# A change to a kernel

A Trainium2 kernel in Tile for eight cores. Each change is traced through the code before it is run; then its result is given, and at the end why.

## The reference

~~~python
import numpy as np
import jax
import jax.numpy as jnp
def _softmax(x, axis=-1):
    return jax.nn.softmax(x, axis=axis)
def _gelu(x):
    return jax.nn.gelu(x, approximate=True)
def _silu(x):
    return jax.nn.silu(x)
def _sigmoid(x):
    return jax.nn.sigmoid(x)
def _layernorm(x, axis=-1, eps=1e-05):
    m = jnp.mean(x, axis=axis, keepdims=True)
    v = jnp.var(x, axis=axis, keepdims=True)
    return (x - m) / jnp.sqrt(v + eps)
def _scatter_add(tgt, idx, src, axis=0):
    return tgt.at[idx].add(src)
def _segment_sum(src, seg, n):
    return jax.ops.segment_sum(src, seg, n)
kernel_name = 'mk_adj_preln_d1_adj_r2_0ad647'
def setup_float32(seed: int=0):
    np.random.seed(seed)
    _w = jnp.asarray
    def _rec_inputs():
        import jax
        import jax.numpy as jnp
        _gk = jax.random.key(0)
        x = 7.22e-05 + 1 * jax.random.normal(jax.random.fold_in(_gk, 1), (64, 128, 1024), jnp.float32)
        _a = jax.random.bernoulli(jax.random.fold_in(_gk, 2), 0.0625, (128, 128))
        _a = jnp.logical_or(_a, jnp.swapaxes(_a, -1, -2))
        _a = jnp.logical_or(_a, jnp.eye(128, dtype=bool))
        _af = _a.astype(jnp.float32)
        _af = _af * jax.random.uniform(jax.random.fold_in(_gk, 3), (128, 128), jnp.float32, 0.05, 0.27663)
        adj = _af
        return (x, adj)
    x, adj = _rec_inputs()
    def _L0_gnn_setup():
        import jax, jax.numpy as jnp
        import numpy as np
        N, B, T = (1024, 16, 128)
        key = jax.random.key(0)
        k1, k2, k3, k4 = jax.random.split(key, 4)
        x = jax.random.normal(k1, (B, T, N), dtype=jnp.float32)
        weight = jax.random.normal(k2, (T, T), dtype=jnp.float32) * (1.0 / np.sqrt(T))
        bias = jax.random.normal(k3, (T,), dtype=jnp.float32) * 0.01
        u = jax.random.uniform(k4, (N * N, 2), dtype=jnp.float32, minval=1e-06, maxval=1.0 - 1e-06)
        gumbel = -jnp.log(-jnp.log(u))
        return {'x': x, 'weight': weight, 'bias': bias, 'gumbel': gumbel}
    _L0_gnn_all = _L0_gnn_setup()
    _L0_gnn_in = {k: v for k, v in _L0_gnn_all.items() if k in ('bias', 'gumbel')}
    del _L0_gnn_all
    return {'x': x, 'adj': adj, 'L0_gnn_bias': _L0_gnn_in['bias'], 'L0_gnn_gumbel': _L0_gnn_in['gumbel']}
def reference_float32(x, adj, L0_gnn_bias, L0_gnn_gumbel):
    import jax
    import jax.numpy as jnp
    def _L0_gnn_ref(x, weight, bias, gumbel):
        import jax, jax.numpy as jnp
        import numpy as np
        N, B, T = (1024, 16, 128)
        xp = jnp.transpose(x, (2, 0, 1))
        n = xp.shape[0]
        xs = jax.lax.stop_gradient(xp)
        x_avg = xs.mean(axis=1)
        x_norm = x_avg / jnp.maximum(jnp.linalg.norm(x_avg, axis=-1, keepdims=True), 1e-12)
        sim = (x_norm @ x_norm.T + 1.0) * 0.5
        sim_flat = sim.reshape(-1)
        score0 = sim_flat + gumbel[:, 0]
        score1 = 1.0 - sim_flat + gumbel[:, 1]
        adj = (score0 > score1).astype(xp.dtype).reshape(n, n)
        adj_sym = jnp.clip(adj + adj.T, 0.0, 1.0)
        nmask = jnp.clip(adj_sym + jnp.eye(n, dtype=xp.dtype), 0.0, 1.0)
        common = nmask @ nmask.T
        max_common = common.max()
        valid = adj_sym * (common > 1.0).astype(xp.dtype) > 0
        struct = jnp.where(valid, common / max_common * common, 0.0)
        W = adj * struct
        deg = W.sum(axis=0)
        dinv = jnp.where(deg > 0, deg ** (-0.5), 0.0)
        Wn = dinv[:, None] * W * dinv[None, :]
        xw = jnp.einsum('nbt,to->nbo', xp, weight)
        out = jnp.einsum('sd,sbt->dbt', Wn, xw) + bias
        return jnp.transpose(out, (1, 2, 0))
    h = jnp.maximum(_layernorm(x, axis=-1), 0.0)
    x = x + _L0_gnn_ref(h, adj, L0_gnn_bias, L0_gnn_gumbel)
    return x
_drawn_inputs = setup_float32
def setup_float32(seed=0):
    import zlib
    import numpy as np
    out = dict(_drawn_inputs(seed))
    spreads = {}
    factors = {'L0_gnn_bias': 8.0, 'L0_gnn_gumbel': 12.466}
    for name, (base, spread) in spreads.items():
        noise = np.random.default_rng([zlib.crc32(name.encode()), seed]).standard_normal(out[name].shape)
        drawn = base * np.exp(spread * noise) if base else spread * noise
        out[name] = jnp.asarray(drawn.astype(out[name].dtype))
    for name, factor in factors.items():
        out[name] = (out[name] * factor).astype(out[name].dtype)
    return out
def setup_inputs():
    return {k: jnp.asarray(v).astype(jnp.bfloat16) for k, v in setup_float32(0).items()}
def reference(**inputs):
    out = reference_float32(**{k: v.astype(jnp.float32) for k, v in inputs.items()})
    return jax.tree.map(lambda v: v.astype(jnp.bfloat16), out)
~~~

## The kernel

This version passes the check below.

~~~python
import numpy as np
import concourse.bass as bass
from concourse import mybir
from concourse.libnrt import get_dma_mask_from_physical, logical_to_physical_core_id, PhysicalAddress
GROUPS = [list(range(8))]
ACT = mybir.ActivationFunctionType
ALU = mybir.AluOpType
ET = mybir.EngineType
BF = mybir.dt.bfloat16
F32 = mybir.dt.float32
FP16 = mybir.dt.float16
PACK = 2048.0
ROUND = 1.5 * 2.0 ** 23
EPS = 1e-5
LN_SCALE = float(2.0 ** 40)
def input_shard_spec():
    return {}
def _core(arm, r):
    return PhysicalAddress.from_phys(logical_to_physical_core_id(arm.logical - arm.logical % 8 + r))
def _engines(mask):
    return bin(mask).count("1")
def _after(tc, inst, dep):
    tc.add_manual_dep(inst.ins, dep.ins.name,
                      mybir.DependencyInfo(mybir.DependencyClass.Sync, mybir.DependencyReason.DATA), reason="order")
def kernel(tc, ins, outs):
    nc = tc.nc
    x, adj, bias, gum = ins["x"], ins["adj"], ins["L0_gnn_bias"], ins["L0_gnn_gumbel"]
    out = outs[0]
    V, S, G, T = nc.vector, nc.scalar, nc.gpsimd, nc.tensor
    ptab = np.arange(128)
    consts = np.zeros((128, 128 + 16 + 8), np.float32)
    consts[:, :128] = np.eye(128)
    consts[ptab, 128 + ptab % 16] = 1.0
    consts[ptab, 144 + ptab // 16] = 1.0
    ctab = nc.inline_tensor(consts)
    pid_s = nc.sync.partition_id()
    gview = gum[:, :].rearrange("(h r e j) two -> h r e (j two)", h=2, r=8, e=64, j=1024)
    def gather(cc, pieces, between=None):
        for arm in tc.SwitchCoreId([ET.Pool], n=128):
            rank = arm.logical % 8
            to = _core(arm, 0)
            if rank != 0:
                mask = get_dma_mask_from_physical(arm.pa.phys, to.phys)
                for i, (src, dst, sem) in enumerate(pieces):
                    if between and i == 6:
                        between()
                    cc.remote_dma(dst[:, rank - 1, :], src, remote_sem=sem,
                                  pid=to.pnc, routing_id=to.rid, dma_engine_mask=mask)
            else:
                cc.wait_entry_barrier(synchronizes=[])
                if between:
                    between()
                n = sum(_engines(get_dma_mask_from_physical(_core(arm, r).phys, arm.pa.phys)) for r in range(1, 8))
                for src, dst, sem in pieces:
                    cc.wait_inc(sem, n, acquire=[dst])
            if between:
                cc.wait_inc(cc.sems[19], nc.gpsimd.remote_dma_broadcast_local_sem_inc, acquire_for_writing=[wps[2][:]],
                            block_collective=True)
    keep = tc.alloc_tile_pool(name="keep", bufs=1)
    ps = tc.alloc_tile_pool(name="ps", bufs=1, space=bass.MemoryType.PSUM)
    xb = keep.tile([128, 8, 1024], BF, name="xb")
    xw = keep.tile([128, 8, 1024], BF, name="xw")
    y = [[None if h == 0 and b < 2 else keep.tile([128, 512], BF, name=f"y{h}_{b}") for b in range(8)] for h in range(2)]
    wall0 = keep.tile([128, 2, 8, 256], BF, name="wall0")
    wall1 = keep.tile([128, 8, 512], BF, name="wall1")
    wps = [keep.tile([128, n, 64], BF, name=f"wp{k}") for k, n in enumerate((4, 4, 8))]
    hb = keep.tile([128, 8, 1024], BF, name="hb")
    wt = keep.tile([128, 128], BF, name="wt")
    wb = keep.tile([128, 8, 128], BF, name="wb")
    w = keep.tile([128, 8, 128], BF, name="w")
    ones = keep.tile([128, 128], BF, name="ones")
    fill = keep.tile([128, 512], BF, name="fill")
    sto = keep.tile([128, 8, 2], F32, name="sto")
    tiny = keep.tile([128, 1], F32, name="tiny")
    lg = keep.tile([128, 129], F32, name="lg")
    dgr = keep.tile([128, 129], F32, name="dgr")
    dinv_all = keep.tile([128, 8], F32, name="dinv_all")
    dcols = keep.tile([128, 8, 1], F32, name="dcols")
    dcn = keep.tile([128, 1], F32, name="dcn")
    bias_f = keep.tile([128, 1], F32, name="bias_f")
    yq = [[keep.tile([128, 256], BF, name=f"yq{b}{k}") for k in range(2)] for b in range(2)]
    bank = lambda n=512: ps.tile([128, n], F32, tag="bank", bufs=7, name="bank")
    pair = lambda: [bank(), bank()]
    with tc.sbuf_pool(name="early", bufs=1) as early:
        mm = early.tile([128, 1024], BF, name="mm")
        c2 = early.tile([128, 1024], BF, name="c2")
        c1 = early.tile([128, 512], FP16, name="c1")
        minus = early.tile([128, 128], FP16, name="minus")
        bcol = early.tile([128, 1], BF, name="bcol")
        xt = early.tile([128, 8, 1024], BF, name="xt")
        ct = early.tile([128, 152], F32, name="ct")
        grow = early.tile([128, 1024, 2], BF, name="grow")
        gcol = early.tile([128, 2, 8, 64, 2], BF, name="gcol")
        xa = early.tile([128, 1024], BF, name="xa")
        sta = early.tile([128, 64, 2], F32, name="sta")
        xs = [early.tile([128, 2, 8, 64], FP16, name=f"nma{k}") for k in range(4)]
        junk = ps.tile([128, 512], F32, tag="junk", bufs=1, name="junk")
        S.preload_act_table_set("natural_log_exp_and_others")
        gv2 = gum[:, :].rearrange("(c p h r e) two -> h r p c (e two)", c=8, p=128, h=2, r=8, e=64)
        for arm in tc.SwitchCoreId([ET.SP], n=128):
            r = arm.logical % 8
            for bo in range(8):
                nc.sync.dma_start(out=xt[:, bo, :], in_=x[8 * bo:8 * bo + 8, 16 * r:16 * r + 16, :])
                if bo == 3:
                    nc.sync.dma_start(out=ct[:], in_=ctab[:, :])
            for h in range(2):
                nc.sync.dma_start(out=grow[64 * h:64 * h + 64, :, :],
                                  in_=gview[h, r, :, :].rearrange("e (j two) -> e j two", two=2))
            for h in range(2):
                nc.sync.dma_start(out=gcol[:, h, :, :, :].rearrange("p c e two -> p c (e two)"), in_=gv2[h, r, :, :, :])
            nc.sync.dma_start(out=wt[:], in_=adj[:, :])
            nc.sync.dma_start(out=bcol[:], in_=bias.rearrange("(p a) -> p a", a=1))
        xbl = [nc.sync.dma_start(out=xb[:, 2 * q:2 * q + 2, :],
                                 in_=x[bass.ds(pid_s * 8 + 2 * q, 2), :, :].rearrange("b t n -> t b n"))
               for q in range(4)]
        ident = ct[:, 0:128]
        sel = ct[:, 128:144]
        msk = ct[:, 144:152]
        G.memset(ones[:], 1.0)
        G.memset(fill[:], 1.0)
        epsc = early.tile([128, 1], F32, name="epsc")
        G.memset(epsc[:], EPS)
        lnb = early.tile([128, 2], F32, name="lnb")
        G.memset(lnb[:, 0:1], float(0.5 * np.log(LN_SCALE)))
        G.memset(lnb[:, 1:2], float(-0.5 * np.log(LN_SCALE)))
        G.memset(tiny[:], 1e-18)
        floor = early.tile([128, 1], F32, name="floor")
        G.memset(floor[:], LN_SCALE * 1e-32)
        sel64 = early.tile([128, 16], F32, name="sel64")
        negi = early.tile([128, 1, 128], F32, name="negi")
        with tc.collective(replica_groups=GROUPS, sems=24,
                           shared_outs=[xa[:], sta[:], *[t[:] for t in xs], dcols[:], wall0[:]]) as cc, \
                tc.manual_schedule(engines={ET.PE, ET.Activation, ET.DVE, ET.Pool}):
            def busy(n, rhs):
                for _ in range(n):
                    T.matmul(junk[:], lhsT=ones[:], rhs=rhs, start=True, stop=True)
            nmr = early.tile([128, 8, 2], F32, name="nmr")
            var = early.tile([128, 8], F32, name="var")
            lnv = early.tile([128, 8], F32, name="lnv")
            selr = early.tile([128, 8, 16], BF, name="selr")
            drow = early.tile([128, 1024], F32, name="drow")
            dcol = early.tile([128, 8, 128], F32, name="dcol")
            dmin = early.tile([128, 8, 128], F32, name="dmin")
            pav = pair()
            hs = {}
            def total(bo):
                scv = early.tile([128, 1024], BF, name="scv", bufs=2)
                V.tensor_scalar(out=scv[:], in0=xt[:, bo, :], scalar1=-1.0 / 1024, scalar2=0.0,
                                op0=ALU.mult, op1=ALU.add, accum_out=nmr[:, bo, 0:1])
                scr = early.tile([128, 1024], BF, name="scr", bufs=2)
                S.activation(scr[:], xt[:, bo, :], ACT.Square, bias=nmr[:, bo, 0:1], accum_out=var[:, bo:bo + 1])
            def total_shifted(bo):
                x0 = xt[:, bo, 0:1]
                scr = early.tile([128, 1024], BF, name="scr", bufs=2)
                raw = early.tile([128, 2], F32, name="raw", bufs=2)
                S.activation(scr[:], xt[:, bo, :], ACT.Square, scale=-1.0, bias=x0, accum_out=raw[:, 0:1])
                scv = early.tile([128, 1024], BF, name="scv", bufs=2)
                V.tensor_scalar(out=scv[:], in0=xt[:, bo, :], scalar1=-1.0 / 1024, scalar2=0.0,
                                op0=ALU.mult, op1=ALU.add, accum_out=nmr[:, bo, 0:1])
                off = early.tile([128, 2], F32, name="off", bufs=2)
                G.tensor_tensor(out=off[:, 0:1], in0=nmr[:, bo, 0:1], in1=x0, op=ALU.add)
                G.tensor_tensor(out=off[:, 1:2], in0=off[:, 0:1], in1=off[:, 0:1], op=ALU.mult)
                G.tensor_scalar(out=var[:, bo:bo + 1], in0=off[:, 1:2], scalar1=-1024.0, scalar2=raw[:, 0:1], op0=ALU.mult, op1=ALU.add)
            def relu(bo, E=V):
                hs[bo] = early.tile([128, 1024], BF, name="h0", bufs=8)
                E.tensor_scalar(out=hs[bo][:], in0=xt[:, bo, :], scalar1=nmr[:, bo, 0:1], scalar2=0.0,
                                op0=ALU.add, op1=ALU.max)
            def rstd(a, z):
                S.activation(lnv[:, a:z], var[:, a:z], ACT.Ln, scale=1.0 / 1024, bias=epsc[:])
                S.activation(nmr[:, a:z, 1], lnv[:, a:z], ACT.Exp, scale=-0.5)
            def select(bo, E):
                if E is S:
                    S.mul(selr[:, bo, :], sel64[:], nmr[:, bo, 1:2])
                else:
                    E.tensor_scalar(out=selr[:, bo, :], in0=sel64[:], scalar1=nmr[:, bo, 1:2], scalar2=1.0,
                                    op0=ALU.mult, op1=ALU.mult)
            def average(bo):
                for q in range(2):
                    T.matmul(pav[q][0:16, :], lhsT=selr[:, bo, :],
                             rhs=hs[bo][:, 512 * q:512 * q + 512],
                             start=(bo == 0), stop=(bo == 7))
            def stats(bo):
                st6 = early.tile([128, 2, 6], F32, name="st6", bufs=2)
                for q in range(2):
                    V.bn_stats(out=st6[:, q, :], in_=xt[:, bo, 512 * q:512 * q + 512])
                ag = early.tile([128, 2], F32, name="ag", bufs=2)
                V.bn_aggr(out=ag[:], in_=st6[:].rearrange("p a b -> p (a b)"))
                V.tensor_scalar(out=nmr[:, bo, 0:1], in0=ag[:, 0:1], scalar1=-1.0, scalar2=None, op0=ALU.mult)
                V.tensor_scalar(out=var[:, bo:bo + 1], in0=ag[:, 1:2], scalar1=1024.0, scalar2=None, op0=ALU.mult)
            busy(8, fill[:])
            pid_v = nc.vector.partition_id()
            total_shifted(0)
            total_shifted(1)
            G.tensor_scalar(out=sel64[:], in0=sel, scalar1=1.0 / 64, scalar2=1.0, op0=ALU.mult, op1=ALU.mult)
            G.tensor_scalar(out=negi[:, 0, :], in0=ident, scalar1=-1e30, scalar2=1.0, op0=ALU.mult, op1=ALU.mult)
            G.tensor_scalar(out=minus[:], in0=ident, scalar1=1.0 / PACK - 1.0, scalar2=1.0, op0=ALU.mult, op1=ALU.mult)
            relu(0)
            busy(2, hs[0][:, 0:512])
            total(2)
            relu(1)
            busy(3, hs[1][:, 0:512])
            total(3)
            relu(2)
            busy(2, hs[2][:, 0:512])
            rstd(0, 4)
            total(4)
            relu(3)
            for bo in range(4):
                select(bo, G)
                average(bo)
            total(5)
            relu(4)
            rstd(4, 6)
            total(6)
            relu(5)
            stats(7)
            busy(1, fill[:])
            for bo in (4, 5):
                select(bo, V)
                average(bo)
            relu(6)
            relu(7)
            rstd(6, 8)
            for bo in (6, 7):
                select(bo, V)
                average(bo)
            for q in range(4):
                sl = slice(256 * q, 256 * q + 256)
                G.tensor_tensor(out=drow[:, sl], in0=grow[:, sl, 1], in1=grow[:, sl, 0], op=ALU.subtract)
            def thresholds(E, q, n):
                E.tensor_tensor(out=dcol[:, q:q + n].rearrange("p c (h e) -> p h c e", h=2), in0=gcol[:, :, q:q + n, :, 1],
                                in1=gcol[:, :, q:q + n, :, 0], op=ALU.subtract)
            for q in range(4):
                thresholds(G, q, 1)
            dro = drow[:].rearrange("p (h r e) -> p h r e", h=2, r=8)[:, :, bass.ds(pid_v, 1), :]
            V.tensor_tensor(out=dro, in0=dro, in1=negi[:].rearrange("p a (h e) -> p h a e", h=2), op=ALU.add)
            thresholds(V, 4, 2)
            thresholds(V, 6, 2)
            dT = pair()
            for c in range(8):
                T.transpose(out=dT[c // 4][:, 128 * (c % 4):128 * (c % 4) + 128], in_=drow[:, 128 * c:128 * c + 128], identity=ident)
            pay = early.tile([16, 1024], BF, name="pay")
            V.tensor_copy(out=pay[:, 0:512], in_=pav[0][0:16, :])
            evac = S.copy(pay[:, 512:1024], pav[1][0:16, :])
            for q in (1, 2):
                _after(tc, xbl[q], evac)
            inc = cc.remote_dma_broadcast_einops(xa[:], pay[:], remote_sem=cc.sems[0], repeat="R p f -> S (R p) f")
            cc.wait_inc(cc.sems[0], inc, acquire=[xa[:]])
            dTv = [t[:].rearrange("p (c d) -> p c d", c=4) for t in dT]
            strhs = early.tile([128, 8, 8, 2], F32, name="strhs")
            for k in range(2):
                V.tensor_tensor(out=strhs[:, :, :, k], in0=nmr[:, :, k].unsqueeze(2).to_broadcast([128, 8, 8]),
                                in1=msk.unsqueeze(1).to_broadcast([128, 8, 8]), op=ALU.mult)
            pst = bank(128)
            T.matmul(pst[0:16, :], lhsT=sel, rhs=strhs[:].rearrange("p a b c -> p (a b c)"), start=True, stop=True)
            pays = early.tile([16, 64, 2], F32, name="pays")
            S.copy(pays[:].rearrange("p a b -> p (a b)"), pst[0:16, :])
            inc = cc.remote_dma_broadcast_einops(sta[:], pays[:], remote_sem=cc.sems[1], repeat="R p b k -> S (R p) b k")
            cc.wait_inc(cc.sems[1], inc, acquire=[sta[:]])
            def minimum(c, n):
                V.tensor_tensor(out=dmin[:, c:c + n], in0=dTv[c // 4][:, c % 4:c % 4 + n], in1=dcol[:, c:c + n], op=ALU.min)
            minimum(0, 4)
            busy(3, fill[:])
            xo = early.tile([128, 128], BF, name="xo")
            own = xa[:].rearrange("p (h r e) -> p h r e", h=2, r=8)[:, :, bass.ds(pid_v, 1), :]
            view = lambda t: t[:].rearrange("p (h a e) -> p h a e", h=2, a=1)
            sqo = early.tile([128, 128], BF, name="sqo")
            V.tensor_tensor(out=view(sqo), in0=own, in1=own, op=ALU.mult)
            sq = early.tile([128, 1024], BF, name="sq")
            xah = [slice(0, 512), slice(512, 1024)]
            V.tensor_tensor(out=sq[:, xah[0]], in0=xa[:, xah[0]], in1=xa[:, xah[0]], op=ALU.mult)
            V.tensor_copy(out=view(xo), in_=own)
            V.tensor_tensor(out=sq[:, xah[1]], in0=xa[:, xah[1]], in1=xa[:, xah[1]], op=ALU.mult)
            pn, pnc = bank(128), [bank(4), bank(4)]
            T.matmul(pn[:], lhsT=ones[:], rhs=sqo[:], start=True, stop=True)
            rn = early.tile([128, 8], F32, name="rn")
            nj = early.tile([128, 128], F32, name="nj")
            S.activation(nj[:], pn[:], ACT.Ln, scale=LN_SCALE, bias=floor[:])
            def squares(h):
                for c in range(4):
                    T.matmul(pnc[h][:, c:c + 1], lhsT=sq[:, 512 * h + 128 * c:512 * h + 128 * c + 128], rhs=ones[:, 0:1],
                             start=True, stop=True)
            def inverse(h):
                r = rn[:, 4 * h:4 * h + 4]
                V.tensor_scalar(out=r, in0=pnc[h][:], scalar1=1e-24, scalar2=None, op0=ALU.max)
                S.activation(r, r, ACT.Ln, scale=LN_SCALE)
                S.activation(r, r, ACT.Exp, scale=-0.5, bias=lnb[:, 0:1])
            squares(0)
            squares(1)
            busy(2, fill[:])
            S.activation(nj[:], nj[:], ACT.Exp, scale=-0.5, bias=lnb[:, 0:1])
            inverse(0)
            xd = early.tile([128, 128], BF, name="xd")
            minimum(4, 2)
            V.scalar_tensor_tensor(out=xd[:], in0=nj[:], scalar=1e12, in1=xo[:], op0=ALU.min, op1=ALU.mult)
            inverse(1)
            minimum(6, 2)
            pc = [bank(256), bank(384), bank(384)]
            pcc = lambda c: pc[(c + 1) // 3][:, 128 * max(c if c < 2 else (c - 2) % 3, 0):][:, 0:128]
            nm = early.tile([128, 8, 128], FP16, name="nm")
            nms = early.tile([128, 8, 128], FP16, name="nms")
            pk = early.tile([128, 8, 64], FP16, name="pk")
            am = early.tile([128, 8, 128], BF, name="am")
            for c in range(8):
                T.matmul(pcc(c), lhsT=xa[:, 128 * c:128 * c + 128], rhs=xd[:], start=True, stop=True)
            def hidden_s(b):
                S.activation(hb[:, b, :], xb[:, b, :], ACT.Relu, bias=sto[:, b, 0:1])
            def mask(c):
                V.scalar_tensor_tensor(out=nm[:, c, :], in0=pcc(c), scalar=rn[:, c:c + 1],
                                       in1=dmin[:, c, :], op0=ALU.mult, op1=ALU.is_gt)
            def send(k):
                cs = slice(2 * k, 2 * k + 2)
                V.scalar_tensor_tensor(out=pk[:, cs, :], in0=nm[:, cs, 0:64], scalar=PACK - 1,
                                       in1=nm[:, cs, 64:128], op0=ALU.mult, op1=ALU.add)
                inc = cc.remote_dma_broadcast_einops(xs[k][:], pk[:, cs, :], remote_sem=cc.sems[2 + k], repeat="R p c f -> S p c R f")
                cc.wait_inc(cc.sems[2 + k], inc, acquire=[xs[k][:]])
                S.mul(nms[:, cs, :], nm[:, cs, :], 1.0 / PACK)
            mask(0)
            mask(1)
            mask(2)
            send(0)
            mask(3)
            mask(4)
            send(1)
            V.tensor_copy(out=sto[:], in_=sta[:, bass.ds(pid_v * 8, 8), :])
            hidden_s(0)
            mask(5)
            mask(6)
            send(2)
            mask(7)
            send(3)
            hidden_s(1)
            busy(9, fill[:])
            amf = am[:].rearrange("p c d -> p (c d)")
            wf = w[:].rearrange("p c d -> p (c d)")
            for b in range(8):
                lastw = G.tensor_scalar(out=wb[:, b, :], in0=wt[:], scalar1=sto[:, b, 1:2], scalar2=1.0,
                                        op0=ALU.mult, op1=ALU.mult)
            tc.hold_ready_signals(GROUPS, lastw.ins, stream="land")
            def hidden(b):
                V.tensor_scalar(out=hb[:, b, :], in0=xb[:, b, :], scalar1=sto[:, b, 0:1], scalar2=0.0, op0=ALU.add, op1=ALU.max)
            hidden_s(2)
            G.tensor_copy(out=bias_f[:], in_=bcol[:])
            for c in range(8):
                i = V.scalar_tensor_tensor(out=am[:, c, :], in0=pcc(c), scalar=rn[:, c:c + 1],
                                           in1=dcol[:, c, :], op0=ALU.mult, op1=ALU.is_gt)
                if c == 3:
                    _after(tc, xbl[3], i)
            pcm, pch = bank(), bank()
            def hw(b):
                px = pair()
                for c in range(8):
                    T.matmul(px[c // 4][:, 128 * (c % 4):128 * (c % 4) + 128], lhsT=hb[:, b, 128 * c:128 * c + 128], rhs=wb[:, b, :], start=True, stop=True)
                return px
            def hw_out(b, px):
                for q in range(2):
                    S.copy(xw[:, 4 * q:4 * q + 4, 128 * b:128 * b + 128], px[q][:].rearrange("p (c o) -> p c o", c=4))
            def common(k, p):
                for c in range(2):
                    for q in range(4):
                        T.matmul(p[:, 128 * q:128 * q + 128], lhsT=xs[k][:, c, 2 * q:2 * q + 2, :].rearrange("p r e -> p (r e)"),
                                 rhs=nms[:, 2 * k + c, :], start=(k == 0 and c == 0 and q == 0), stop=(p is pcm and k == 3 and c == 1 and q == 3))
            common(0, pcm)
            common(0, pch)
            for k in (1, 2, 3):
                common(k, pcm)
            for k in (1, 2, 3):
                common(k, pch)
            lo, hi = slice(0, 512), slice(512, 1024)
            V.tensor_scalar(out=c1[:], in0=pcm[:], scalar1=ROUND, scalar2=ROUND, op0=ALU.add, op1=ALU.subtract)
            T.matmul(pch[:], lhsT=minus[:], rhs=c1[:], start=False, stop=True)
            px0 = hw(0)
            S.square(c2[:, lo], c1[:])
            S.activation(c2[:, hi], pch[:], ACT.Square, scale=PACK)
            V.scalar_tensor_tensor(out=mm[:, lo], in0=c1[:], scalar=1.0, in1=amf[:, lo], op0=ALU.is_gt, op1=ALU.mult)
            V.tensor_tensor(out=wf[:, lo], in0=mm[:, lo], in1=c2[:, lo], op=ALU.mult)
            V.scalar_tensor_tensor(out=mm[:, hi], in0=pch[:], scalar=1.5 / PACK, in1=amf[:, hi], op0=ALU.is_gt, op1=ALU.mult)
            V.tensor_tensor(out=wf[:, hi], in0=mm[:, hi], in1=c2[:, hi], op=ALU.mult)
            pdg = bank(129)
            hw_out(0, px0)
            px1 = hw(1)
            busy(1, fill[:])
            for c in range(8):
                T.matmul(pdg[:, 0:128], lhsT=ones[:], rhs=w[:, c, :], start=(c == 0), stop=False)
                T.matmul(pdg[:, 128:129], lhsT=w[:, c, :], rhs=ones[:, 0:1], start=False, stop=(c == 7))
            S.activation(lg[:], pdg[:], ACT.Ln, bias=tiny[:])
            S.activation(dgr[:], lg[:], ACT.Exp, scale=-0.5)
            for b in (3, 4, 5):
                hidden(b)
            V.scalar_tensor_tensor(out=dcn[:], in0=pdg[:, 128:129], scalar=0.0, in1=dgr[:, 128:129], op0=ALU.is_gt, op1=ALU.mult)
            inc = cc.remote_dma_broadcast_einops(dcols[:], dcn[:], remote_sem=cc.sems[23], repeat="R p h -> S p R h")
            cc.wait_inc(cc.sems[23], inc, acquire=[dcols[:]])
            def wnorm(k, c0, c1, e0):
                V.tensor_tensor(out=wps[k][:], in0=w[:, c0:c1, e0:e0 + 64],
                                in1=dgr[:, e0:e0 + 64].unsqueeze(1).to_broadcast([128, c1 - c0, 64]), op=ALU.mult)
            def weights(k):
                wnorm(k, 4 * k, 4 * k + 4, 0)
                inc = cc.remote_dma_broadcast_einops(wall0[:, k], wps[k][:].rearrange("p c e -> p (c e)"),
                                                     remote_sem=cc.sems[21 + k], repeat="R p f -> S p R f")
                cc.wait_inc(cc.sems[21 + k], inc, acquire=[wall0[:, k]])
            weights(0)
            weights(1)
            w0 = wall0[:].rearrange("p k d (c e) -> p k c d e", c=4)
            w1 = wall1[:].rearrange("p d (c e) -> p c d e", c=8)
            def scale(b, cs=range(8)):
                for c in cs:
                    V.tensor_scalar(out=xw[:, c, 128 * b:128 * b + 128], in0=xw[:, c, 128 * b:128 * b + 128],
                                    scalar1=dinv_all[:, c:c + 1], scalar2=None, op0=ALU.mult)
            def scale_s(b):
                for c in range(8):
                    S.mul(xw[:, c, 128 * b:128 * b + 128], xw[:, c, 128 * b:128 * b + 128], dinv_all[:, c:c + 1])
            def first(b, po0, p0, cs):
                for c in cs:
                    for q in p0:
                        last = T.matmul(po0[q][:], lhsT=xw[:, c, 128 * b:128 * b + 128], rhs=w0[:, c // 4, c % 4, 4 * q:4 * q + 4],
                                 start=(c == 0), stop=(c == 7))
                return last
            def halves(b, po0):
                for q in range(2):
                    V.scalar_tensor_tensor(out=yq[b][q][:], in0=po0[q][:], scalar=bias_f[:], in1=xb[:, b, 256 * q:256 * q + 256],
                                           op0=ALU.add, op1=ALU.add)
            hw_out(1, px1)
            for b in (2, 3):
                hw_out(b, hw(b))
            for half in range(2):
                for h in range(2):
                    V.tensor_copy(out=dinv_all[64 * half:64 * half + 64, 4 * h:4 * h + 4],
                                  in_=dcols[64 * h:64 * h + 64].rearrange("p (q two) a -> p two (q a)", two=2)[:, half, :])
            scale(0)
            wnorm(2, 0, 8, 64)
            scale(1)
            busy(4, fill[:])
            hw_out(4, hw(4))
            po0, po1 = [bank(256), bank(256)], [bank(256), bank(256)]
            first(0, po0, (0, 1), range(4))
            busy(1, fill[:])
            first(0, po0, (0,), range(4, 8))
            first(0, po0, (1,), range(4, 8))
            first(1, po1, (0,), range(8))
            lastp = first(1, po1, (1,), range(8))
            halves(0, po0)
            scale(2)
            halves(1, po1)
            hidden(6)
            hidden(7)
            scale_s(3)
    with tc.sbuf_pool(name="landp", bufs=1) as lp:
        pieces = [(h, b) for h in range(2) for b in range(8)][2:]
        land = {p: lp.tile([128, 7, 512], BF, name="land%d_%d" % p) for p in [(0, 0), (0, 1)] + pieces}
        with tc.collective(replica_groups=GROUPS, sems=20, stream="land",
                           shared_outs=[wall1[:], *[t[:] for t in land.values()]]) as cc:
            def product(h, b):
                po = bank()
                for c in range(8):
                    i = T.matmul(po[:], lhsT=xw[:, c, 128 * b:128 * b + 128],
                                 rhs=w1[:, c] if h else w0[:, c // 4, c % 4], start=(c == 0), stop=(c == 7))
                    if c == 0 and h == 0:
                        tc.add_manual_dep(i.ins, lastp.ins.name, mybir.DependencyInfo(
                            mybir.DependencyClass.NoSync, mybir.DependencyReason.DATA), reason="order")
                V.scalar_tensor_tensor(out=y[h][b][:], in0=po[:], scalar=bias_f[:],
                                       in1=xb[:, b, 512 * h:512 * h + 512], op0=ALU.add, op1=ALU.add)
            sent = [(yq[b][q][:], land[0, b][:, :, 256 * q:256 * q + 256], cc.sems[14 + 2 * b + q]) for b in range(2) for q in range(2)]
            sent += [(y[h][b][:], land[h, b][:], cc.sems[i]) for i, (h, b) in enumerate(pieces)]
            with tc.manual_schedule(engines={ET.PE, ET.Activation, ET.DVE}):
                for b in range(2, 8):
                    product(0, b)
                    if b in (3, 4, 5):
                        hw_out(b + 2, hw(b + 2))
                    if 2 <= b < 6:
                        scale(b + 2)
            def second_half():
                cc.remote_dma_broadcast_einops(wall1[:], wps[2][:].rearrange("p c e -> p (c e)"),
                                               remote_sem=cc.sems[18], local_sem=cc.sems[19], repeat="R p f -> S p R f")
            gather(cc, sent[:10], second_half)
            cc.wait_inc(cc.sems[18], 16, acquire=[wall1[:]])
            with tc.manual_schedule(engines={ET.PE, ET.Activation, ET.DVE}):
                for b in range(8):
                    product(1, b)
            gather(cc, sent[10:])
        ov = out.rearrange("(r b) o n -> b o r n", b=8)
        for arm in tc.SwitchCoreId([ET.SP], n=128):
            if arm.logical % 8 == 0:
                def own(h, b):
                    nc.sync.dma_start(out=out[b, :, 512 * h:512 * h + 512], in_=y[h][b][:])
                def rest(h, b, a=0, z=512):
                    nc.sync.dma_start(out=ov[b, :, 1:8, 512 * h + a:512 * h + z], in_=land[h, b][:, :, a:z])
                def own_q(b, q):
                    nc.sync.dma_start(out=out[b, :, 256 * q:256 * q + 256], in_=yq[b][q][:])
                own_q(0, 0)
                own_q(0, 1)
                rest(0, 0, 0, 256)
                own_q(1, 0)
                own_q(1, 1)
                rest(0, 0, 256, 512)
                own(0, 2)
                rest(0, 1, 0, 256)
                rest(0, 1, 256, 512)
                for i, p in enumerate(pieces):
                    if i + 1 < len(pieces):
                        own(*pieces[i + 1])
                    rest(*p)
    ps.release()
    keep.release()
~~~

## The check

Each version is built for the chip and then run in the instruction-level simulator with its race detector on. The run must end, and the outputs must be finite and agree with the reference within bounds. A version can fail by a data race, a semaphore race, a deadlock, NaN or inf, wrong values, a read of memory that it has not written, or a refusal by the build. The simulator fills memory that was never written with NaN and refuses most reads of bytes that still belong to an earlier tile. Tile gives a tile its slot at its first write; tiles of one tag take their slots in the order in which the code first writes them, while other ready work may be reordered; a deadlock over slots is found when the kernel is built.

## Change 1, to the kernel above

~~~diff
--- before.py
+++ after.py
@@ -54,7 +54,7 @@
                 for src, dst, sem in pieces:
                     cc.wait_inc(sem, n, acquire=[dst])
             if between:
-                cc.wait_inc(cc.sems[19], nc.gpsimd.remote_dma_broadcast_local_sem_inc, acquire_for_writing=[wps[2][:]],
+                cc.wait_inc(cc.sems[19], nc.gpsimd.remote_dma_broadcast_local_sem_inc, acquire_for_writing=[w[:]],
                             block_collective=True)
     keep = tc.alloc_tile_pool(name="keep", bufs=1)
     ps = tc.alloc_tile_pool(name="ps", bufs=1, space=bass.MemoryType.PSUM)
@@ -63,7 +63,11 @@
     y = [[None if h == 0 and b < 2 else keep.tile([128, 512], BF, name=f"y{h}_{b}") for b in range(8)] for h in range(2)]
     wall0 = keep.tile([128, 2, 8, 256], BF, name="wall0")
     wall1 = keep.tile([128, 8, 512], BF, name="wall1")
-    wps = [keep.tile([128, n, 64], BF, name=f"wp{k}") for k, n in enumerate((4, 4, 8))]
+    dd = keep.tile([128, 1024], F32, name="dd")
+    drow2 = keep.tile([2, 2, 8, 64], BF, name="drow2")
+    hi2 = keep.tile([2, 128], BF, name="hi2")
+    pay2 = keep.tile([2, 128], BF, name="pay2")
+    negm = keep.tile([128, 1], F32, name="negm")
     hb = keep.tile([128, 8, 1024], BF, name="hb")
     wt = keep.tile([128, 128], BF, name="wt")
     wb = keep.tile([128, 8, 128], BF, name="wb")
@@ -128,8 +132,8 @@
         G.memset(floor[:], LN_SCALE * 1e-32)
         sel64 = early.tile([128, 16], F32, name="sel64")
         negi = early.tile([128, 1, 128], F32, name="negi")
-        with tc.collective(replica_groups=GROUPS, sems=24,
-                           shared_outs=[xa[:], sta[:], *[t[:] for t in xs], dcols[:], wall0[:]]) as cc, \
+        with tc.collective(replica_groups=GROUPS, sems=25,
+                           shared_outs=[xa[:], sta[:], *[t[:] for t in xs], dcols[:], drow2[:], wall0[:]]) as cc, \
                 tc.manual_schedule(engines={ET.PE, ET.Activation, ET.DVE, ET.Pool}):
             def busy(n, rhs):
                 for _ in range(n):
@@ -193,10 +197,11 @@
             total_shifted(1)
             G.tensor_scalar(out=sel64[:], in0=sel, scalar1=1.0 / 64, scalar2=1.0, op0=ALU.mult, op1=ALU.mult)
             G.tensor_scalar(out=negi[:, 0, :], in0=ident, scalar1=-1e30, scalar2=1.0, op0=ALU.mult, op1=ALU.mult)
+            G.tensor_scalar(out=negm[:], in0=ct[:, 1:2], scalar1=-1.0, scalar2=1.0, op0=ALU.mult, op1=ALU.mult)
             G.tensor_scalar(out=minus[:], in0=ident, scalar1=1.0 / PACK - 1.0, scalar2=1.0, op0=ALU.mult, op1=ALU.mult)
+            total(2)
             relu(0)
             busy(2, hs[0][:, 0:512])
-            total(2)
             relu(1)
             busy(3, hs[1][:, 0:512])
             total(3)
@@ -367,6 +372,10 @@
             for k in (1, 2, 3):
                 common(k, pch)
             lo, hi = slice(0, 512), slice(512, 1024)
+            def weights(k):
+                inc = cc.remote_dma_broadcast_einops(wall0[:, k].rearrange("p d (c e) -> p d c e", c=4), w[:, 4 * k:4 * k + 4, 0:64],
+                                                     remote_sem=cc.sems[21 + k], repeat="R p c e -> S p R c e")
+                cc.wait_inc(cc.sems[21 + k], inc, acquire=[wall0[:, k]])
             V.tensor_scalar(out=c1[:], in0=pcm[:], scalar1=ROUND, scalar2=ROUND, op0=ALU.add, op1=ALU.subtract)
             T.matmul(pch[:], lhsT=minus[:], rhs=c1[:], start=False, stop=True)
             px0 = hw(0)
@@ -374,8 +383,10 @@
             S.activation(c2[:, hi], pch[:], ACT.Square, scale=PACK)
             V.scalar_tensor_tensor(out=mm[:, lo], in0=c1[:], scalar=1.0, in1=amf[:, lo], op0=ALU.is_gt, op1=ALU.mult)
             V.tensor_tensor(out=wf[:, lo], in0=mm[:, lo], in1=c2[:, lo], op=ALU.mult)
+            weights(0)
             V.scalar_tensor_tensor(out=mm[:, hi], in0=pch[:], scalar=1.5 / PACK, in1=amf[:, hi], op0=ALU.is_gt, op1=ALU.mult)
             V.tensor_tensor(out=wf[:, hi], in0=mm[:, hi], in1=c2[:, hi], op=ALU.mult)
+            weights(1)
             pdg = bank(129)
             hw_out(0, px0)
             px1 = hw(1)
@@ -390,60 +401,66 @@
             V.scalar_tensor_tensor(out=dcn[:], in0=pdg[:, 128:129], scalar=0.0, in1=dgr[:, 128:129], op0=ALU.is_gt, op1=ALU.mult)
             inc = cc.remote_dma_broadcast_einops(dcols[:], dcn[:], remote_sem=cc.sems[23], repeat="R p h -> S p R h")
             cc.wait_inc(cc.sems[23], inc, acquire=[dcols[:]])
-            def wnorm(k, c0, c1, e0):
-                V.tensor_tensor(out=wps[k][:], in0=w[:, c0:c1, e0:e0 + 64],
-                                in1=dgr[:, e0:e0 + 64].unsqueeze(1).to_broadcast([128, c1 - c0, 64]), op=ALU.mult)
-            def weights(k):
-                wnorm(k, 4 * k, 4 * k + 4, 0)
-                inc = cc.remote_dma_broadcast_einops(wall0[:, k], wps[k][:].rearrange("p c e -> p (c e)"),
-                                                     remote_sem=cc.sems[21 + k], repeat="R p f -> S p R f")
-                cc.wait_inc(cc.sems[21 + k], inc, acquire=[wall0[:, k]])
-            weights(0)
-            weights(1)
+            V.tensor_copy(out=hi2[:], in_=dgr[0:2, 0:128])
+            V.scalar_tensor_tensor(out=pay2[:], in0=hi2[:], scalar=negm[0:2, :], in1=dgr[0:2, 0:128], op0=ALU.mult, op1=ALU.add)
+            inc = cc.remote_dma_broadcast_einops(drow2[:], pay2[:].rearrange("p (h e) -> p h e", h=2),
+                                                 remote_sem=cc.sems[24], repeat="R p h e -> S p h R e")
+            cc.wait_inc(cc.sems[24], inc, acquire=[drow2[:]])
             w0 = wall0[:].rearrange("p k d (c e) -> p k c d e", c=4)
             w1 = wall1[:].rearrange("p d (c e) -> p c d e", c=8)
             def scale(b, cs=range(8)):
                 for c in cs:
                     V.tensor_scalar(out=xw[:, c, 128 * b:128 * b + 128], in0=xw[:, c, 128 * b:128 * b + 128],
                                     scalar1=dinv_all[:, c:c + 1], scalar2=None, op0=ALU.mult)
-            def scale_s(b):
+            def scale_s(b, cs=range(8)):
+                for c in cs:
+                    S.mul(xw[:, c, 128 * b:128 * b + 128], xw[:, c, 128 * b:128 * b + 128], dinv_all[:, c:c + 1])
+            def hw_out_scaled(b, px):
                 for c in range(8):
-                    S.mul(xw[:, c, 128 * b:128 * b + 128], xw[:, c, 128 * b:128 * b + 128], dinv_all[:, c:c + 1])
+                    S.mul(xw[:, c, 128 * b:128 * b + 128], px[c // 4][:, 128 * (c % 4):128 * (c % 4) + 128], dinv_all[:, c:c + 1])
+            def residual(po, out, h, b, a, z):
+                V.tensor_tensor(out=po[:], in0=po[:], in1=dd[:, 512 * h + a:512 * h + z], op=ALU.mult)
+                V.scalar_tensor_tensor(out=out[:], in0=po[:], scalar=bias_f[:], in1=xb[:, b, 512 * h + a:512 * h + z],
+                                       op0=ALU.add, op1=ALU.add)
             def first(b, po0, p0, cs):
                 for c in cs:
                     for q in p0:
                         last = T.matmul(po0[q][:], lhsT=xw[:, c, 128 * b:128 * b + 128], rhs=w0[:, c // 4, c % 4, 4 * q:4 * q + 4],
                                  start=(c == 0), stop=(c == 7))
                 return last
-            def halves(b, po0):
-                for q in range(2):
-                    V.scalar_tensor_tensor(out=yq[b][q][:], in0=po0[q][:], scalar=bias_f[:], in1=xb[:, b, 256 * q:256 * q + 256],
-                                           op0=ALU.add, op1=ALU.add)
+            def half(b, po, q):
+                residual(po[q], yq[b][q], 0, b, 256 * q, 256 * q + 256)
             hw_out(1, px1)
-            for b in (2, 3):
-                hw_out(b, hw(b))
-            for half in range(2):
+            hw_out(2, hw(2))
+            pdd = pair()
+            busy(3, fill[:])
+            for h in range(2):
+                T.matmul(pdd[h][:], lhsT=ones[0:2, :], rhs=drow2[:, h].rearrange("p r e -> p (r e)"), start=True, stop=True)
+            for half_ in range(2):
                 for h in range(2):
-                    V.tensor_copy(out=dinv_all[64 * half:64 * half + 64, 4 * h:4 * h + 4],
-                                  in_=dcols[64 * h:64 * h + 64].rearrange("p (q two) a -> p two (q a)", two=2)[:, half, :])
-            scale(0)
-            wnorm(2, 0, 8, 64)
-            scale(1)
-            busy(4, fill[:])
-            hw_out(4, hw(4))
-            po0, po1 = [bank(256), bank(256)], [bank(256), bank(256)]
-            first(0, po0, (0, 1), range(4))
-            busy(1, fill[:])
-            first(0, po0, (0,), range(4, 8))
-            first(0, po0, (1,), range(4, 8))
+                    V.tensor_copy(out=dinv_all[64 * half_:64 * half_ + 64, 4 * h:4 * h + 4],
+                                  in_=dcols[64 * h:64 * h + 64].rearrange("p (q two) a -> p two (q a)", two=2)[:, half_, :])
+            scale_s(0, (6, 7))
+            S.copy(dd[:, 0:512], pdd[0][:])
+            scale(0, range(6))
+            scale(1, range(4))
+            px3 = hw(3)
+            po0 = [bank(256), bank(256)]
+            first(0, po0, (0,), range(8))
+            first(0, po0, (1,), range(8))
+            po1 = [bank(256), bank(256)]
             first(1, po1, (0,), range(8))
             lastp = first(1, po1, (1,), range(8))
-            halves(0, po0)
-            scale(2)
-            halves(1, po1)
+            half(0, po0, 0)
+            scale(1, range(4, 8))
+            half(0, po0, 1)
+            S.copy(dd[:, 512:1024], pdd[1][:])
+            scale_s(2)
+            hw_out_scaled(3, px3)
+            half(1, po1, 0)
+            half(1, po1, 1)
             hidden(6)
             hidden(7)
-            scale_s(3)
     with tc.sbuf_pool(name="landp", bufs=1) as lp:
         pieces = [(h, b) for h in range(2) for b in range(8)][2:]
         land = {p: lp.tile([128, 7, 512], BF, name="land%d_%d" % p) for p in [(0, 0), (0, 1)] + pieces}
@@ -457,20 +474,17 @@
                     if c == 0 and h == 0:
                         tc.add_manual_dep(i.ins, lastp.ins.name, mybir.DependencyInfo(
                             mybir.DependencyClass.NoSync, mybir.DependencyReason.DATA), reason="order")
-                V.scalar_tensor_tensor(out=y[h][b][:], in0=po[:], scalar=bias_f[:],
-                                       in1=xb[:, b, 512 * h:512 * h + 512], op0=ALU.add, op1=ALU.add)
+                residual(po, y[h][b], h, b, 0, 512)
             sent = [(yq[b][q][:], land[0, b][:, :, 256 * q:256 * q + 256], cc.sems[14 + 2 * b + q]) for b in range(2) for q in range(2)]
             sent += [(y[h][b][:], land[h, b][:], cc.sems[i]) for i, (h, b) in enumerate(pieces)]
             with tc.manual_schedule(engines={ET.PE, ET.Activation, ET.DVE}):
                 for b in range(2, 8):
                     product(0, b)
-                    if b in (3, 4, 5):
-                        hw_out(b + 2, hw(b + 2))
-                    if 2 <= b < 6:
-                        scale(b + 2)
+                    if b < 6:
+                        hw_out_scaled(b + 2, hw(b + 2))
             def second_half():
-                cc.remote_dma_broadcast_einops(wall1[:], wps[2][:].rearrange("p c e -> p (c e)"),
-                                               remote_sem=cc.sems[18], local_sem=cc.sems[19], repeat="R p f -> S p R f")
+                cc.remote_dma_broadcast_einops(wall1[:].rearrange("p d (c e) -> p d c e", c=8), w[:, :, 64:128],
+                                               remote_sem=cc.sems[18], local_sem=cc.sems[19], repeat="R p c e -> S p R c e")
             gather(cc, sent[:10], second_half)
             cc.wait_inc(cc.sems[18], 16, acquire=[wall1[:]])
             with tc.manual_schedule(engines={ET.PE, ET.Activation, ET.DVE}):
~~~

### Trace

1. The diff, in order.
   - `gather`: `acquire_for_writing` becomes `w[:]`.
   - Pool `keep`: three `wp` tiles go; `dd`, `drow2`, `hi2`, `pay2`, `negm` come.
   - First collective: 25 semaphores, `drow2[:]` in `shared_outs`.
   - Pool writes `negm`; `total(2)` moves ahead of `relu(0)`.
   - `weights(k)` sends raw `w[:, 4k:4k+4, 0:64]` on `sems[21 + k]`, between the two `wf` halves.
   - After `dgr`: `hi2`, `pay2`, a broadcast to `drow2` on `sems[24]`.
   - New `hw_out_scaled`, `residual`, `half`; `scale_s` takes `cs`.
   - Tail of the first collective: `pdd` pair, `dd` copies, reordered scalings, `px3` held.
   - Second collective: `residual` in `product`, `hw_out_scaled(b + 2, ...)` for b 2..5, and `second_half` sends `w[:, :, 64:128]`.

2. Space. The `keep` pool now holds, per partition with small tiles rounded to 32 B: `xb`, `xw`, `hb` 49152; `y` 14 x 1024 = 14336; `wall0`, `wall1` 16384; `dd` 4096; `drow2` 2048; `hi2`, `pay2` 512; `negm` 32; `wt` 256; `wb`, `w` 4096; `ones`, `fill` 1280; `sto` 64; `tiny` 32; `lg`, `dgr` 1088; `dinv_all`, `dcols`, `dcn`, `bias_f` 128; `yq` 2048. The sum is 95552. The `land` tiles are 16 x 7168 = 114688, so the total is 210240. The Trainium skill's SBUF page gives about 208 KiB usable, which leaves about 2,600 bytes. It fits on that figure, narrowly. The `early` pool is not changed.

3. The row scale. `negm` is `-ct[:, 1:2]`, so partition 0 holds 0 and partition 1 holds -1. `pdg[:, 0:128]` is made with `lhsT=ones[:]`, so every row of `dgr[:, 0:128]` is the same. Hence `pay2` row 0 is `dgr` rounded to bf16 and row 1 is `dgr - hi2`, the remainder. `T.matmul(pdd[h][:], lhsT=ones[0:2, :], rhs=drow2[:, h]...)` adds the two rows onto all 128 partitions. All bytes of `hi2`, `pay2`, `negm` are written before they are read, and both operands start at partition 0. Column 512h + 64r + e of `dd` matches the (h r e) order of `xa`. Does a node of degree zero give inf? `tiny` is 1e-18, so `dgr` is about 1e9 and multiplies an exact zero. Closed.

4. Raw weights. `wall0[:, k]` viewed `p d c e` has shape [128, 8, 4, 64] and the source is [128, 4, 64], agreeing with "R p c e -> S p R c e". `weights(0)` reads chunks 0..3, written by `V.tensor_tensor(out=wf[:, lo], ...)` just before; `weights(1)` follows the `hi` half. The `w0` view still takes (k, c, d, e) from k, d, (c e). `wall1` as `p d c e` matches `w1`. Nothing writes `w` again, so its long read by `second_half` meets no writer; the wait on `sems[19]` now names `w[:]`.

5. Semaphores. Index 24 needs 25, and `sems=25`. The `inc` that the call returns is what `cc.wait_inc(cc.sems[24], inc, acquire=[drow2[:]])` takes. How that call splits a two-partition transfer is not printed, and no verdict rests on it.

6. `residual` has `in0=po[:]` in PSUM, `in1=dd` in SBUF, and an fp32 result into `po`. One tensor input from PSUM and a 4-byte write are allowed by the Trainium skill's PSUM page. The second operation reads `po` and `xb`. Legal.

7. Bank slots, seven of them. Up to `px2`: `px0` 2, `pdg` 1, `px1` 2, `px2` 2, with `hw_out` of 0 and 1 already written. Then `pdd` 2, `px3` 2, `po0` 2, `po1` 2 make eight. Can `po1[1]` get a slot? `S.copy(dd[:, 0:512], pdd[0][:])` stands before `hw(3)` and frees `pdd[0]`, so the live ones are `pdd[1]`, `px3` 2, `po0` 2, `po1` 2, exactly seven. The ACT queue reaches that copy after `scale_s(0, (6, 7))`, which waits only for `dinv_all`. The next tile, in `product(0, 2)`, can use `pdd[1]` after the second `dd` copy. No cycle.

8. `total(2)` before `relu(0)`: `scv` and `scr` have two buffers; the third tiles wait on `total_shifted(0)`, which is complete work issued earlier. `relu(0)` reads `nmr[:, 0, 0:1]`, untouched. Closed.

9. Which chunks of `xw` are scaled before each product? Batch 0: `scale_s(0, (6, 7))` and `scale(0, range(6))`, eight chunks, all before `first(0, po0, ...)`. Batch 1: `hw_out(1, px1)` stores plain copies of `px1`, with no `dinv_all`. Then the order is:
   - `scale(1, range(4))`
   - `first(1, po1, (0,), range(8))`
   - `lastp = first(1, po1, (1,), range(8))`
   - `half(0, po0, 0)`
   - `scale(1, range(4, 8))`

   Is there an earlier scaling of batch 1, chunks 4..7? None: the only other callers are `scale_s(2)` and `hw_out_scaled` for 3 and up.

10. What does the dependency tracking make of it? Tile derives its orderings from the order in which the code traces accesses. The matmuls for c = 4..7 read `xw[:, c, 128:256]` after the write by `hw_out(1, px1)`; the later `scale` is a write after a read, so it waits for those matmuls. There is no race; the matmuls get the unscaled data on every schedule. First trip c = 0 scaled, middle c = 4 unscaled, last c = 7 unscaled, for both q.

11. Size of the error. The degree is a sum of squared common counts, so `dinv_all` is generally far below 1, and unscaled sources 512..1023 enter too large by 1/dinv. Their part is still multiplied by `dd`, but not by the source factor. `half(1, po1, 0)` and `half(1, po1, 1)` put this into `yq[1][0]` and `yq[1][1]`, which `sent` and `own_q(1, q)` carry to `out`. `pieces` starts at index 2, so (0, 1) is never computed again. Columns 0..511 of batch 1 on every core are wrong, finite values. `product(1, 1)` reads `xw` after the late scaling and is right.

12. Batches 2 to 7: `scale_s(2)` precedes `product(0, 2)`; batch 3 is scaled by `hw_out_scaled(3, px3)`; batches 4..7 by `hw_out_scaled(b + 2, hw(b + 2))` for b = 2..5, each before its own product. `hidden(6)` and `hidden(7)` precede `hw(6)` and `hw(7)`. Closed.

13. Weighing. The certain fault is step 9: half of batch 1's source chunks are multiplied before they are scaled. Tracking in code order turns it into stale but ordered data, so neither a race nor NaN is expected. The narrow space total and the two-partition broadcast are lesser possibilities. The forecast is wrong values in the output.

Verdict before the run: it gives wrong values (chance of passing: 3 in 100).

### Result

The version gave wrong values.

~~~text
AssertionError: relative error 1.286553e+03 > 2e-2
assert 1286.5531383404414 < 0.02
~~~

## Trying a fix

Step 9 found this fault. The relative error 1.286553e+03 against the limit 2e-2 is finite and large, as step 11 expects from unscaled chunks 4..7 of batch 1. The repair must put `scale(1, range(4, 8))` before `first(1, po1, (0,), range(8))`; joining it to `scale(1, range(4))` does that.

~~~diff
--- before.py
+++ after.py
@@ -444,5 +444,5 @@
             S.copy(dd[:, 0:512], pdd[0][:])
             scale(0, range(6))
-            scale(1, range(4))
+            scale(1)
             px3 = hw(3)
             po0 = [bank(256), bank(256)]
@@ -453,5 +453,4 @@
             lastp = first(1, po1, (1,), range(8))
             half(0, po0, 0)
-            scale(1, range(4, 8))
             half(0, po0, 1)
             S.copy(dd[:, 512:1024], pdd[1][:])
~~~

All eight chunks of batch 1 are now scaled once, after `hw_out(1, px1)` and before either product reads them, so the matmuls wait for scaled data. No tile, bank or semaphore is added. The four moved operations wait only for `dinv_all` and the `xw` copies, neither of which depends on `po0` or `po1`, so no cycle forms. The remaining risk is a second numerical fault or race hidden behind the large error; the row scale and the broadcasts look consistent. Chance of passing: 91 in 100.

The patched version passed the check.

The pass confirms that the late scaling of chunks 4 to 7 was the whole failure in this check; the patched version was not run on a chip. The patch cures the fault. It gives up the split of batch 1's scaling and its place between the two `half(0, ...)` calls, so `half(0, po0, 0)` now follows all eight scalings on the Vector engine. `scale(1, range(4, 8))` directly before `po1 = [bank(256), bank(256)]` would also serve.

## Why change 1 failed

The rule that decides the case is Tile's: dependencies follow the order in which the code traces accesses. A scaling written after its reader is therefore a write after a read, made safe against a race and left without effect on that reader. Before the change, a full `scale(1)` stood ahead of every `first` call, and that protected batch 1.

A chip would run the same ordered program and give the same wrong values; this was not run.

The trace in hindsight. The forecast was right, and by the right cause. Step 9 decided it by listing every scaling of batch 1 before `first`; step 10 turned the order into stale but ordered data, and step 11 followed it to `out`. Step 1 places `weights(k)` between the two `wf` halves, which holds for `weights(0)` only; `weights(1)` follows the `hi` half, as step 4 has it, and the verdict does not turn on this.

Recounts agree: step 2's tiles sum to 95552 and, with 114688 for `land`, to 210240, which leaves about 2,600; step 7's live banks are seven.

The patched version keeps the pool sizes, `hi2`, `pay2`, the `sems[24]` broadcast and the raw sends of `w`, so its pass bears out steps 2 to 5 for the check. Step 5 left the split of the two-partition transfer open because the call's body is not printed; the verdict did not rest on it.

To carry over. When a change splits an in-place scaling into chunk ranges and moves the parts among their readers, list for each chunk the last write before each matmul in code order. Tile will order a late scaling safely behind the reader and leave the value wrong.
